# A change to a kernel

A Trainium2 kernel in raw Bass. Each change is traced through the code before it is run; then its result is given, and at the end why.

## The inputs

The reference program's inputs, by name, type and shape:

~~~text
x: float32 [4, 512, 128]
ctx_1024: float32 [4, 77, 128]
L0_ffn_gate_w: float32 [128, 8]
L0_ffn_bias: float32 [8]
L0_ffn_up_w: float32 [8, 128, 512]
L0_ffn_up_b: float32 [8, 512]
L0_ffn_down_w: float32 [8, 512, 128]
L0_ffn_down_b: float32 [8, 128]
L0_ffn_sw_up: float32 [128, 512]
L0_ffn_sb_up: float32 [512]
L0_ffn_sw_down: float32 [512, 128]
L0_ffn_sb_down: float32 [128]
~~~

## The kernel

This version passes the check below. Parts that the changes do not touch are left out, as marked.

~~~python
from contextlib import ExitStack
import concourse.bass as bass
from concourse import mybir
F32 = mybir.dt.float32
F16 = mybir.dt.float16
U32 = mybir.dt.uint32
ALU = mybir.AluOpType
ACT = mybir.ActivationFunctionType
AX_X = mybir.AxisListType.X
P = 128
B, S, H = 4, 512, 128
SMALL = 77
TILES = B * S // P
TPB = S // P
BLOCKS = 16
W = S // BLOCKS
STEPS = SMALL + BLOCKS - 1
LANES = B * BLOCKS
CHUNKS = 4
CHUNK = STEPS // CHUNKS
PAD = BLOCKS - 1
ROWS = SMALL + 2 * PAD
BIG = 1e30
EPS = 1e-5
E, TOP = 8, 2
I = 4 * H
NCH = I // P
SLOTS = 3
EXPERT_TILES = -(-((TOP * B * S + E * (P - 1)) // P) // SLOTS) * SLOTS
ROUNDS = EXPERT_TILES // SLOTS
WSCALE = 256.0
OUT_SCALE = 0.1
def build(nc, x, ctx_in, gate_w, gate_b, up_w, up_b, down_w, down_b, sw_up, sb_up, sw_down, sb_down, out):
    with ExitStack() as stack:
        def sb(name, shape, dt=F32):
            return stack.enter_context(nc.sbuf_tensor(name, shape, dt))
        def sem(name):
            return stack.enter_context(nc.semaphore(name))
        banks = [stack.enter_context(nc.psum_tensor(f"bank{i}", [P, 512], F32)) for i in range(8)]
        arena_a = sb("arena_a", [P, STEPS * (W + 1)])
        arena_b = sb("arena_b", [P, (STEPS + 1) * (W + 1)])
        arena_c = sb("arena_c", [P, STEPS * (W + 1)])
        arena_d = sb("arena_d", [P, STEPS * (W + 2)])
# ... lines 44 to 47 left out
        arena_e = sb("arena_e", [P, STEPS * W])
        arena_f = sb("arena_f", [P, STEPS * (W + 1)])
        arena_g = sb("arena_g", [P, (STEPS + 1) * (W + 1)])
        up = arena_e[0:LANES, :].rearrange("l (s w) -> l s w", w=W)
# ... lines 52 to 61 left out
        ident = sb("ident", [P, P])
# ... lines 63 to 78 left out
        up_hi = sb("up_hi", [P, (E + 1) * I], F16)
        up_lo = sb("up_lo", [P, (E + 1) * I], F16)
        down_hi = sb("down_hi", [P, (E + 1) * I], F16)
        down_lo = sb("down_lo", [P, (E + 1) * I], F16)
# ... lines 83 to 86 left out
        bias_ld = sb("bias_ld", [64, I])
        bias_hi = sb("bias_hi", [64, I], F16)
        bias_rows = sb("bias_rows", [P, I], F16)
        expert_sel = sb("expert_sel", [P, E * P], F16)
        sb_upT = sb("sb_upT", [P, NCH])
        down_b_all = sb("down_b_all", [E + 1, H])
        rank_key = sb("rank_key", [P, E])
# ... lines 94 to 106 left out
        before = sb("before", [P, P], F16)
        ones16 = sb("ones16", [P, P], F16)
        carry_on = sb("carry_on", [P, E, TILES])
        thresholds = sb("thresholds", [P, TILES])
        tile_no = sb("tile_no", [1, EXPERT_TILES])
        in_tile = sb("in_tile", [P, E, TILES])
        running = sb("running", [P, E, TILES])
        offset = sb("offset", [P, E, TILES])
        exceeds = sb("exceeds", [P, E, TILES])
        tiles_of = sb("tiles_of", [P, E])
        tiles_upto = sb("tiles_upto", [P, E])
        tiles_before = sb("tiles_before", [P, E])
# ... lines 119 to 123 left out
        tile_expert = sb("tile_expert", [1, EXPERT_TILES], U32)
        yT_hi = arena_a[:, 0:TILES * P // 2].bitcast(F16)
        yT_lo = arena_a[:, TILES * P // 2:TILES * P].bitcast(F16)
# ... lines 127 to 129 left out
        def within(arena, start, shape, dt=F32):
            n = 1
            for m in shape:
                n *= m
            n = n // 2 if dt == F16 else n
            view = arena[:, start:start + n]
            view = view.bitcast(F16) if dt == F16 else view
            names = " ".join("abc"[:len(shape)])
            sizes = dict(zip("abc", shape))
            return view.rearrange(f"p ({names}) -> p {names}", **sizes), start + n
        x_flat = x_sb[:].rearrange("p n d -> p (n d)")
        yT_flat = yT[:].rearrange("p b s -> p (b s)")
        total, at = within(x_flat, 0, (2, TPB, H))
        result, at = within(x_flat, at, (2, TPB, H))
        hid, at = within(yT_flat, 0, (SLOTS, I))
        x_row, at = within(yT_flat, at, (SLOTS, H))
        shared_hi, at = within(arena_e, 0, (2, NCH, S), F16)
        y_row, at = within(arena_e, at, (SLOTS, H))
        xT_hi, at = within(arena_e, at, (SLOTS, P), F16)
        xT_lo, at = within(arena_e, at, (SLOTS, P), F16)
        shared_lo, at = within(arena_f, 0, (2, NCH, S), F16)
        hid_hi, at = within(arena_f, at, (SLOTS, I), F16)
        hid_lo, at = within(arena_g, 0, (SLOTS, I), F16)
        shared_g, at = within(arena_g, at, (2, S))
        zeros = sb("zeros", [P, H])
        peak = sb("peak", [P, B, TPB])
        peak_eps = sb("peak_eps", [P, B, TPB])
        inv_peak = sb("inv_peak", [P, B, TPB])
        dist_dram = nc.dram_tensor("dist_dram", (B, ROWS, S), F32, kind="Internal")
        path_dram = nc.dram_tensor("path_dram", (B, ROWS, S), F32, kind="Internal")
        sorted_dram = nc.dram_tensor("sorted_dram", (EXPERT_TILES * P, H), F32, kind="Internal")
        expert_dram = nc.dram_tensor("expert_dram", (EXPERT_TILES * P, H), F32, kind="Internal")
        x_in = [sem(f"x_in{b}") for b in range(B)]
        ctx_ld = sem("ctx_ld")
        small_ld = sem("small_ld")
# ... lines 165 to 168 left out
        ffn_const_ready = sem("ffn_const_ready")
        pool_step = sem("pool_step")
# ... lines 171 to 219 left out
        gatesT_ready = sem("gatesT_ready")
        slots_ready = sem("slots_ready")
        table_ready = sem("table_ready")
        zeroed = sem("zeroed")
        scattered = sem("scattered")
        x_row_in = [sem(f"x_row_in{k}") for k in range(SLOTS)]
        xT_in_psum = sem("xT_in_psum")
        xT_hi_ready = sem("xT_hi_ready")
        xT_ready = sem("xT_ready")
        up_done = sem("up_done")
        gelu_done = sem("gelu_done")
        hid_hi_ready = sem("hid_hi_ready")
        hid_ready = sem("hid_ready")
        y_done = sem("y_done")
        y_row_ready = sem("y_row_ready")
        y_row_out = [sem(f"y_row_out{k}") for k in range(SLOTS)]
        s_up_done = sem("s_up_done")
# ... lines 237 to 245 left out
        out_done = [sem(f"out_done{i}") for i in range(2)]
        x_tiles = x.rearrange("b (n p) d -> b p n d", p=P)
        out_tiles = out.rearrange("b (n p) d -> b p n d", p=P)
        UP_BANK, XT_BANK, Y_BANK, S_UP_BANK, S_DOWN_BANK = 0, 3, 4, 5, 7
        def batch_tiles(b):
            return slice(b * TPB, (b + 1) * TPB)
        def skewed(dram, b, s0, s1):
            last = BLOCKS - 1
            return bass.AP(tensor=dram, offset=(b * ROWS + PAD + s0 - last) * S + last * W,
                           ap=[[S - W, BLOCKS], [S, s1 - s0], [1, W]])
        block = stack.enter_context(nc.Block())
        @block.sync
        def _(sp):
# ... lines 259 to 280 left out
            with nc.allow_non_contiguous_dma(reason="512 numbers, once"):
                sp.dma_start(sb_upT[:], sb_up.rearrange("(c p) -> p c", p=P)).then_inc(small_ld, 16)
            sp.wait_ge(ffn_const_ready, 1)
            sp.dma_start(sorted_dram.ap().rearrange("(j p) d -> p j d", p=P),
                         zeros[:].unsqueeze(1).to_broadcast([P, EXPERT_TILES, H])).then_inc(zeroed, 16)
            for e in range(E + 1):
                for m in range(2):
                    n = 2 * e + m
                    if n >= 2:
                        sp.wait_ge(halves_lo, n - 1)
                    if m == 0:
                        sp.dma_start(stage[:, 0, :], up_w[e] if e < E else sw_up).then_inc(stage_ld[0], 16)
                    else:
                        src = down_w[e] if e < E else sw_down
# ... lines 295 to 302 left out
            sp.wait_ge(path_out, 16 * B * CHUNKS)
            for b in range(B):
                sp.dma_start(path_rows[:, b, :], path_dram.ap()[b, PAD:PAD + SMALL, :]).then_inc(rows_in[b], 16)
            def load(j, k):
                sp.dma_start(x_row[:, k, :], sorted_dram.ap()[bass.ds(j * P, P), :]).then_inc(x_row_in[k], 16)
            def store(j, k):
                sp.wait_ge(y_row_ready, j + 1)
                sp.dma_start(expert_dram.ap()[bass.ds(j * P, P), :], y_row[:, k, :]).then_inc(y_row_out[k], 16)
            sp.wait_ge(scattered, 16 * TOP * TILES)
            for k in range(SLOTS):
                load(k, k)
            for k in range(SLOTS):
                sp.wait_ge(xT_in_psum, k + 1)
                load(SLOTS + k, k)
                if k == 2:
                    store(0, 0)
            with sp.Fori(1, ROUNDS - 1) as i:
                for k in range(SLOTS):
                    sp.wait_ge(xT_in_psum, i * SLOTS + (k + 1))
                    load(i * SLOTS + (k + SLOTS), k)
                    store(i * SLOTS + (k - 2), (k - 2) % SLOTS)
            for j in range(EXPERT_TILES - SLOTS - 2, EXPERT_TILES):
                store(j, j % SLOTS)
            for b in range(B):
                sp.wait_ge(result_ready, b + 1)
# ... lines 328 to 331 left out
        def _(pool):
            pool.memset(ident[:], 0.0).then_inc(pool_step, 1)
            pool.memset(ones[:], 1.0)
            pool.memset(eps[:], EPS)
# ... lines 336 to 353 left out
            pool.memset(before[:], 1.0)
            pool.memset(ones16[:], 1.0)
            pool.memset(carry_on[:], 1.0)
            pool.iota(thresholds[:], pattern=[[P, TILES]], base=0, channel_multiplier=0,
                      allow_small_or_imprecise_dtypes=True)
            pool.iota(tile_no[:], pattern=[[1, EXPERT_TILES]], base=0, channel_multiplier=0,
                      allow_small_or_imprecise_dtypes=True).then_inc(pool_step, 1)
            pool.wait_ge(pool_step, 3)
            pool.memset(carry_on[:, :, 0], 0.0)
            pool.affine_select(out=before[:], in_=before[:], compare_op=ALU.is_ge, fill=0.0, base=-1,
                               pattern=[[1, P]], channel_multiplier=-1)
            sel = expert_sel[:].rearrange("p (e t) -> p e t", e=E)
            pool.affine_select(out=sel, in_=sel, compare_op=ALU.not_equal, fill=1.0, base=0,
                               pattern=[[-1, E], [0, P]], channel_multiplier=1).then_inc(pool_step, 1)
            pool.wait_ge(pool_step, 4)
            pool.affine_select(out=sel, in_=sel, compare_op=ALU.not_equal, fill=1.0, base=-32,
                               pattern=[[-1, E], [0, P]], channel_multiplier=1).then_inc(ffn_const_ready, 1)
            pool.wait_ge(small_hi, 1)
            pool.tensor_tensor(bias_rows[32:32 + E, :], bias_ld[32:32 + E, :], bias_hi[32:32 + E, :], ALU.subtract
                               ).then_inc(pool_step, 1)
            pool.wait_ge(pool_step, 5)
            pool.tensor_tensor(gate_lo[:], gate_ld[:], gate_hi[:], ALU.subtract).then_inc(weights_ready, 1)
            for e in range(E + 1):
                cols = slice(e * I, (e + 1) * I)
                for m, (hi, lo) in enumerate(((up_hi, up_lo), (down_hi, down_lo))):
                    pool.wait_ge(halves_hi, 2 * e + m + 1)
                    pool.tensor_tensor(lo[:, cols], stage[:, m, :], hi[:, cols], ALU.subtract).then_inc(halves_lo, 1)
            pool.wait_ge(zeroed, 16)
            pool.wait_ge(slots_ready, 1)
            for t in range(TILES):
# ... lines 384 to 397 left out
        def _(act):
# ... lines 399 to 444 left out
            for b in range(B):
                act.activation(gatesT[:, b * S:(b + 1) * S], banks[b][0:E + 1, :], ACT.Copy).then_inc(gatesT_ready, 1)
            def shared_pair(q):
                for n in range(2 * q * NCH, (2 * q + 2) * NCH):
                    act.wait_ge(s_up_done, n + 1)
                    if n >= 2:
                        act.wait_ge(s_hid_ready, n - 1)
                    act.activation(shared_g[:, n % 2, :], banks[S_UP_BANK + n % 2][:], ACT.Gelu,
                                   bias=sb_upT[:, n % NCH:n % NCH + 1], scale=1.0 / WSCALE).then_inc(s_gelu_done, 1)
            def x_high(j, k):
                act.wait_ge(xT_in_psum, j + 1)
                act.activation(xT_hi[:, k, :], banks[XT_BANK][:, 0:P], ACT.Copy).then_inc(xT_hi_ready, 1)
            def gelu(j, k, first=False):
                act.wait_ge(up_done, j + 1)
                if not first:
                    act.wait_ge(hid_ready, j - 2)
                act.activation(hid[:, k, :], banks[UP_BANK + k][:], ACT.Gelu, scale=1.0 / WSCALE
                               ).then_inc(gelu_done, 1)
            def y_copy(j, k, i, first=False):
                act.wait_ge(y_done, j + 1)
                if not first:
                    act.wait_ge(y_row_out[k], i * 16)
                act.activation(y_row[:, k, :], banks[Y_BANK][:, 0:H], ACT.Copy).then_inc(y_row_ready, 1)
            shared_pair(0)
            x_high(0, 0)
            x_high(1, 1)
            for k in range(SLOTS):
                gelu(k, k, first=True)
                x_high(k + 2, (k + 2) % SLOTS)
                if k == 2:
                    y_copy(0, 0, 0, first=True)
            for j in range(SLOTS, 2 * SLOTS):
                gelu(j, j % SLOTS)
                x_high(j + 2, (j + 2) % SLOTS)
                y_copy(j - 2, (j - 2) % SLOTS, 1, first=(j - 2 < SLOTS))
            with act.Fori(2, ROUNDS - 1) as i:
                for k in range(SLOTS):
                    j = i * SLOTS + k
                    gelu(j, k)
                    x_high(j + 2, (k + 2) % SLOTS)
                    y_copy(j - 2, (k - 2) % SLOTS, i - 1 if k < 2 else i)
            for j in range(EXPERT_TILES - SLOTS, EXPERT_TILES + 2):
                if j < EXPERT_TILES:
                    gelu(j, j % SLOTS)
                if j + 2 < EXPERT_TILES:
                    x_high(j + 2, (j + 2) % SLOTS)
                y_copy(j - 2, (j - 2) % SLOTS, (j - 2) // SLOTS)
            shared_pair(1)
        @block.tensor
        def _(pe):
            pe.wait_ge(const_ready, 1)
            pe.wait_ge(ctx_ld, 16)
            for b in range(B):
                mm = pe.transpose(banks[7][:, b * SMALL:(b + 1) * SMALL], ctx_sb[:, b, :], ident[0:SMALL, 0:SMALL])
            mm.then_inc(ctxT_in_psum, 1)
            for b in range(B):
                for n in range(TPB):
# ... lines 502 to 537 left out
            for t in range(TILES):
                mm = pe.transpose(banks[t // TPB][0:E + 1, t % TPB * P:(t % TPB + 1) * P], gates[:, t, :], ident[:])
            mm.then_inc(gatesT_in_psum, 1)
            pe.wait_ge(halves_lo, 2 * (E + 1))
            pe.wait_ge(slots_ready, 1)
            def three_passes(o, a_hi, a_lo, b_hi, b_lo, start, stop):
                pe.matmul(o, a_hi, b_hi, start=start, stop=False)
                pe.matmul(o, a_hi, b_lo, start=False, stop=False)
                return pe.matmul(o, a_lo, b_hi, start=False, stop=stop)
            def shared_up(b):
                for c in range(NCH):
                    n = b * NCH + c
                    if n >= 2:
                        pe.wait_ge(s_gelu_done, n - 1)
                    w = slice(E * I + c * P, E * I + (c + 1) * P)
                    t = slice(b * S, (b + 1) * S)
                    three_passes(banks[S_UP_BANK + n % 2][:], up_hi[:, w], up_lo[:, w], yT_hi[:, t], yT_lo[:, t],
                                 True, True).then_inc(s_up_done, 1)
            def shared_down(b):
                pe.wait_ge(s_hid_ready, (b + 1) * NCH)
                pe.wait_ge(gatesT_ready, B)
                if b:
                    pe.wait_ge(acc_ready, b)
                for n in range(TPB):
                    o = banks[S_DOWN_BANK][:, n * H:(n + 1) * H]
                    t = b * TPB + n
                    pe.matmul(o, gatesT[:, t * P:(t + 1) * P], down_b_all[:], start=True, stop=False)
                    for c in range(NCH):
                        w = slice(E * I + c * P, E * I + (c + 1) * P)
                        h = slice(n * P, (n + 1) * P)
                        mm = three_passes(o, shared_hi[:, b % 2, c, h], shared_lo[:, b % 2, c, h],
                                          down_hi[:, w], down_lo[:, w], False, c == NCH - 1)
                mm.then_inc(s_down_done, 1)
            def shared_pair(q):
                for b in (2 * q, 2 * q + 1):
                    shared_up(b)
                for b in (2 * q, 2 * q + 1):
                    shared_down(b)
            def turn(j, k, r):
                pe.wait_ge(x_row_in[k], (r + 1) * 16)
                pe.transpose(banks[XT_BANK][:, 0:P], x_row[:, k, :], ident[:]).then_inc(xT_in_psum, 1)
            def expert(j):
                return pe.value_load(tile_expert[0:1, bass.ds(j, 1)], min_val=0, max_val=E - 1)
            def up(j, k, first=False):
                e = expert(j)
                pe.wait_ge(xT_ready, j + 1)
                if not first:
                    pe.wait_ge(gelu_done, j - 2)
                for c in range(NCH):
                    o = banks[UP_BANK + k][:, c * P:(c + 1) * P]
                    pe.matmul(o, bias_rows[:, c * P:(c + 1) * P], expert_sel[:, bass.ts(e, P)], start=True, stop=False)
                    w = bass.ds(e * I + c * P, P)
                    mm = three_passes(o, up_hi[:, w], up_lo[:, w], xT_hi[:, k, :], xT_lo[:, k, :], False, True)
                mm.then_inc(up_done, 1)
            def down(j, k, first=False):
                e = expert(j)
                pe.wait_ge(hid_ready, j + 1)
                if not first:
                    pe.wait_ge(y_row_ready, j)
                for c in range(NCH):
                    w = bass.ds(e * I + c * P, P)
                    h = slice(c * P, (c + 1) * P)
                    mm = three_passes(banks[Y_BANK][:, 0:H], hid_hi[:, k, h], hid_lo[:, k, h], down_hi[:, w],
                                      down_lo[:, w], c == 0, c == NCH - 1)
                mm.then_inc(y_done, 1)
            def later_turn(j, k, r):
                pe.wait_ge(xT_ready, j)
                turn(j, k, r)
            shared_pair(0)
            pe.wait_ge(table_ready, 1)
            turn(0, 0, 0)
            later_turn(1, 1, 0)
            for j in range(SLOTS):
                up(j, j, first=True)
                later_turn(j + 2, (j + 2) % SLOTS, (j + 2) // SLOTS)
                if j == 2:
                    down(0, 0, first=True)
            with pe.Fori(1, ROUNDS - 1) as i:
                for k in range(SLOTS):
                    j = i * SLOTS + k
                    up(j, k)
                    later_turn(j + 2, (k + 2) % SLOTS, i if k == 0 else i + 1)
                    down(j - 2, (k - 2) % SLOTS)
            for j in range(EXPERT_TILES - SLOTS, EXPERT_TILES + 2):
                if j < EXPERT_TILES:
                    up(j, j % SLOTS)
                if j + 2 < EXPERT_TILES:
                    later_turn(j + 2, (j + 2) % SLOTS, (j + 2) // SLOTS)
                down(j - 2, (j - 2) % SLOTS)
            shared_pair(1)
        @block.vector
        def _(dve):
            def norm_stats(src, b, stats_sem, var_sem):
                for n in range(b * TPB, (b + 1) * TPB):
                    ins = dve.bn_stats(stats[:, n, :], src[:, n, :])
                ins.then_inc(stats_sem, 1)
                dve.wait_ge(stats_sem, b + 1)
                for n in range(b * TPB, (b + 1) * TPB):
                    ins = dve.bn_aggr(mv[:, n, :], stats[:, n, :])
                ins.then_inc(var_sem, 1)
            def norm_apply(src, b, sd_sem, rstd_sem, y_sem):
                t = batch_tiles(b)
                dve.wait_ge(sd_sem, b + 1)
                dve.reciprocal(rstd[:, t], sd[:, t]).then_inc(rstd_sem, 1)
                dve.wait_ge(rstd_sem, b + 1)
                for n in range(b * TPB, (b + 1) * TPB):
                    ins = dve.tensor_scalar(y[:, n, :], src[:, n, :], mv[:, n, 0:1], rstd[:, n:n + 1],
                                            ALU.subtract, ALU.mult)
                    if y_sem is y_ready:
                        ins.then_inc(y_sem, 1)
                if y_sem is not y_ready:
                    ins.then_inc(y_sem, 1)
# ... lines 650 to 722 left out
            for b in range(B):
                dve.wait_ge(y2T_hi_ready, b + 1)
                dve.tensor_tensor(yT_lo[:, b * S:(b + 1) * S], banks[4 + b][:], yT_hi[:, b * S:(b + 1) * S],
                                  ALU.subtract).then_inc(y2T_lo_ready, 1)
            def per_tile(v):
                return v.unsqueeze(2).to_broadcast([P, TILES, E])
            def per_expert(v):
                return v.unsqueeze(1).to_broadcast([P, TILES, E])
            def each_tile(v):
                return v.unsqueeze(2).to_broadcast([P, E, TILES])
            steps = [0]
            def routed(ins):
                steps[0] += 1
                ins.then_inc(route, 1)
                dve.wait_ge(route, steps[0])
            dve.wait_ge(logits_in_psum, 1)
            dve.scalar_tensor_tensor(logits[:], banks[0][:, 0:TILES * E].rearrange("p (n e) -> p n e", e=E),
                                     1.0 / WSCALE, per_expert(gate_b_sb[:]), ALU.mult, ALU.add).then_inc(logits_ready, 1)
            dve.wait_ge(score_ready, 1)
            for k, sc in enumerate((score, score2)):
# ... lines 743 to 747 left out
                if k == 0:
                    routed(dve.scalar_tensor_tensor(score2[:], pick[:, 0], -4.0, score[:], ALU.mult, ALU.add))
            dve.tensor_tensor(picked[:], pick[:, 0], pick[:, 1], ALU.add).then_inc(picked_ready, 1)
            routed(dve.scalar_tensor_tensor(denom[:], top[:, 0, :], 1e-6, top[:, 1, :], ALU.add, ALU.add))
            routed(dve.reciprocal(denom[:], denom[:]))
# ... lines 753 to 756 left out
            routed(dve.tensor_tensor_scan(running[:].rearrange("p e n -> p (e n)"),
                                          carry_on[:].rearrange("p e n -> p (e n)"),
                                          in_tile[:].rearrange("p e n -> p (e n)"), 0.0, ALU.mult, ALU.add))
            routed(dve.tensor_tensor(exceeds[:], each_tile(running[:, :, TILES - 1]),
                                     thresholds[:].unsqueeze(1).to_broadcast([P, E, TILES]), ALU.is_gt))
            routed(dve.tensor_tensor(offset[:], running[:], in_tile[:], ALU.subtract))
            routed(dve.tensor_reduce(tiles_of[:], exceeds[:], AX_X, ALU.add))
            routed(dve.tensor_tensor_scan(tiles_upto[:], ones[:, 0:E], tiles_of[:], 0.0, ALU.mult, ALU.add))
            routed(dve.tensor_tensor(tiles_before[:], tiles_upto[:], tiles_of[:], ALU.subtract))
            routed(dve.scalar_tensor_tensor(offset[:], each_tile(tiles_before[:]), float(P), offset[:], ALU.mult, ALU.add))
            routed(dve.tensor_tensor(place[:], banks[4][:, 0:P].rearrange("p (n e) -> p n e", e=E),
                                     offset[:].rearrange("p e n -> p n e"), ALU.add))
            for k in range(TOP):
# ... lines 770 to 772 left out
            for k in range(TOP):
                routed(dve.scalar_tensor_tensor(part[:, k], pick[:, k], WSCALE, per_tile(weight[:, k, :]),
                                                ALU.mult, ALU.mult))
            dve.tensor_tensor(gates[:, :, 0:E], part[:, 0], part[:, 1], ALU.add).then_inc(gates_ready, 1)
            routed(dve.tensor_tensor(past[:], tiles_upto[0:1, :].unsqueeze(1).to_broadcast([1, EXPERT_TILES, E]),
                                     tile_no[:].unsqueeze(2).to_broadcast([1, EXPERT_TILES, E]), ALU.is_le))
            routed(dve.tensor_reduce(tile_expert_f[:], past[:], AX_X, ALU.add))
            dve.tensor_scalar(tile_expert[:], tile_expert_f[:], float(E - 1), None, ALU.min).then_inc(table_ready, 1)
            def shared_pair(q):
                for b in (2 * q, 2 * q + 1):
                    for c in range(NCH):
                        n = b * NCH + c
                        dve.wait_ge(s_gelu_done, n + 1)
                        if b >= 2:
                            dve.wait_ge(s_down_done, b - 1)
                        dve.tensor_copy(shared_hi[:, b % 2, c, :], shared_g[:, n % 2, :]).then_inc(s_hi_ready, 1)
                        dve.wait_ge(s_hi_ready, n + 1)
                        dve.tensor_tensor(shared_lo[:, b % 2, c, :], shared_g[:, n % 2, :], shared_hi[:, b % 2, c, :],
                                          ALU.subtract).then_inc(s_hid_ready, 1)
                for b in (2 * q, 2 * q + 1):
                    dve.wait_ge(s_down_done, b + 1)
                    dve.tensor_copy(acc[:, b * TPB * H:(b + 1) * TPB * H], banks[S_DOWN_BANK][:]).then_inc(acc_ready, 1)
            def x_low(j, k):
                dve.wait_ge(xT_hi_ready, j + 1)
                dve.tensor_tensor(xT_lo[:, k, :], banks[XT_BANK][:, 0:P], xT_hi[:, k, :], ALU.subtract
                                  ).then_inc(xT_ready, 1)
            def hidden_halves(j, k, first=False):
                dve.wait_ge(gelu_done, j + 1)
                if not first:
                    dve.wait_ge(y_done, j - 2)
                dve.tensor_copy(hid_hi[:, k, :], hid[:, k, :]).then_inc(hid_hi_ready, 1)
                dve.wait_ge(hid_hi_ready, j + 1)
                dve.tensor_tensor(hid_lo[:, k, :], hid[:, k, :], hid_hi[:, k, :], ALU.subtract).then_inc(hid_ready, 1)
            shared_pair(0)
            x_low(0, 0)
            x_low(1, 1)
            for j in range(SLOTS):
                hidden_halves(j, j, first=True)
                x_low(j + 2, (j + 2) % SLOTS)
            with dve.Fori(1, ROUNDS - 1) as i:
                for k in range(SLOTS):
                    hidden_halves(i * SLOTS + k, k)
                    x_low(i * SLOTS + (k + 2), (k + 2) % SLOTS)
            for j in range(EXPERT_TILES - SLOTS, EXPERT_TILES):
                hidden_halves(j, j % SLOTS)
                if j + 2 < EXPERT_TILES:
                    x_low(j + 2, (j + 2) % SLOTS)
            shared_pair(1)
            for b in range(B):
                tot, tsteps = total[:, b % 2], b * TOP * TPB
                dve.wait_ge(acc_ready, b + 1)
                dve.wait_ge(gather_in[b], 16 * TOP * TPB)
                for k in range(TOP):
                    if k:
# ... lines 827 to 849 left out
_INS = ["x", "ctx_1024"] + ["L0_ffn_" + n for n in ("gate_w", "bias", "up_w", "up_b", "down_w", "down_b",
                                                   "sw_up", "sb_up", "sw_down", "sb_down")]
def kernel(**inputs):
# ... lines 853 to 857 left out
    for name in _INS:
        a = np.ascontiguousarray(inputs[name])
        arrays[f"in_{name}"] = a
        args.append(nc.dram_tensor(f"in_{name}", a.shape, mybir.dt.from_np(a.dtype), kind="ExternalInput").ap())
    args.append(nc.dram_tensor("out_0", (B, S, H), F32, kind="ExternalOutput").ap())
# ... lines 863 to 866 left out
~~~

## The check

Each version is built for the chip and then run in the instruction-level simulator with its race detector on. The run must end, and the outputs must be finite and agree with the reference within bounds. A version can fail by a data race, a semaphore race, a deadlock, NaN or inf, wrong values, a read of memory that it has not written, or a refusal by the build. The simulator fills memory that was never written with NaN and refuses most reads of bytes that still belong to an earlier tile.

## Change 1, to the kernel above

~~~diff
--- before.py
+++ after.py
@@ -25,8 +25,12 @@
 E, TOP = 8, 2
 I = 4 * H
 NCH = I // P
-SLOTS = 3
-EXPERT_TILES = -(-((TOP * B * S + E * (P - 1)) // P) // SLOTS) * SLOTS
+SLOTS = 2
+HALVES = 2
+ET = 2 * P
+PARTS = ET // P
+TILES_EACH = B * S // ET
+EXPERT_TILES = -(-((TOP * B * S + E * (ET - 1)) // ET) // SLOTS) * SLOTS
 ROUNDS = EXPERT_TILES // SLOTS
 WSCALE = 256.0
 OUT_SCALE = 0.1
@@ -87,7 +91,7 @@
         bias_ld = sb("bias_ld", [64, I])
         bias_hi = sb("bias_hi", [64, I], F16)
         bias_rows = sb("bias_rows", [P, I], F16)
-        expert_sel = sb("expert_sel", [P, E * P], F16)
+        expert_sel = sb("expert_sel", [P, E * ET], F16)
         sb_upT = sb("sb_upT", [P, NCH])
         down_b_all = sb("down_b_all", [E + 1, H])
         rank_key = sb("rank_key", [P, E])
@@ -107,12 +111,12 @@
         before = sb("before", [P, P], F16)
         ones16 = sb("ones16", [P, P], F16)
         carry_on = sb("carry_on", [P, E, TILES])
-        thresholds = sb("thresholds", [P, TILES])
+        thresholds = sb("thresholds", [P, TILES_EACH])
         tile_no = sb("tile_no", [1, EXPERT_TILES])
         in_tile = sb("in_tile", [P, E, TILES])
         running = sb("running", [P, E, TILES])
         offset = sb("offset", [P, E, TILES])
-        exceeds = sb("exceeds", [P, E, TILES])
+        exceeds = sb("exceeds", [P, E, TILES_EACH])
         tiles_of = sb("tiles_of", [P, E])
         tiles_upto = sb("tiles_upto", [P, E])
         tiles_before = sb("tiles_before", [P, E])
@@ -141,15 +145,15 @@
         yT_flat = yT[:].rearrange("p b s -> p (b s)")
         total, at = within(x_flat, 0, (2, TPB, H))
         result, at = within(x_flat, at, (2, TPB, H))
-        hid, at = within(yT_flat, 0, (SLOTS, I))
-        x_row, at = within(yT_flat, at, (SLOTS, H))
+        hid, at = within(yT_flat, 0, (SLOTS, HALVES, I * PARTS // HALVES))
         shared_hi, at = within(arena_e, 0, (2, NCH, S), F16)
-        y_row, at = within(arena_e, at, (SLOTS, H))
-        xT_hi, at = within(arena_e, at, (SLOTS, P), F16)
-        xT_lo, at = within(arena_e, at, (SLOTS, P), F16)
+        y_row, at = within(arena_e, at, (SLOTS, PARTS, H))
+        xT_hi, at = within(arena_e, at, (SLOTS, ET), F16)
+        xT_lo, at = within(arena_a, TILES * P, (SLOTS, ET), F16)
         shared_lo, at = within(arena_f, 0, (2, NCH, S), F16)
-        hid_hi, at = within(arena_f, at, (SLOTS, I), F16)
-        hid_lo, at = within(arena_g, 0, (SLOTS, I), F16)
+        x_row, at = within(arena_f, at, (SLOTS, PARTS, H))
+        hid_hi, at = within(arena_d, TILES * H, (SLOTS, HALVES, I * PARTS // HALVES), F16)
+        hid_lo, at = within(arena_g, 0, (SLOTS, HALVES, I * PARTS // HALVES), F16)
         shared_g, at = within(arena_g, at, (2, S))
         zeros = sb("zeros", [P, H])
         peak = sb("peak", [P, B, TPB])
@@ -157,8 +161,8 @@
         inv_peak = sb("inv_peak", [P, B, TPB])
         dist_dram = nc.dram_tensor("dist_dram", (B, ROWS, S), F32, kind="Internal")
         path_dram = nc.dram_tensor("path_dram", (B, ROWS, S), F32, kind="Internal")
-        sorted_dram = nc.dram_tensor("sorted_dram", (EXPERT_TILES * P, H), F32, kind="Internal")
-        expert_dram = nc.dram_tensor("expert_dram", (EXPERT_TILES * P, H), F32, kind="Internal")
+        sorted_dram = nc.dram_tensor("sorted_dram", (EXPERT_TILES * ET, H), F32, kind="Internal")
+        expert_dram = nc.dram_tensor("expert_dram", (EXPERT_TILES * ET, H), F32, kind="Internal")
         x_in = [sem(f"x_in{b}") for b in range(B)]
         ctx_ld = sem("ctx_ld")
         small_ld = sem("small_ld")
@@ -246,7 +250,8 @@
         out_done = [sem(f"out_done{i}") for i in range(2)]
         x_tiles = x.rearrange("b (n p) d -> b p n d", p=P)
         out_tiles = out.rearrange("b (n p) d -> b p n d", p=P)
-        UP_BANK, XT_BANK, Y_BANK, S_UP_BANK, S_DOWN_BANK = 0, 3, 4, 5, 7
+        UP_BANK, XT_BANK, Y_BANK, S_UP_BANK, S_DOWN_BANK = 0, 4, 5, 6, 7
+        S_UP_BANKS = 6, 3
         def batch_tiles(b):
             return slice(b * TPB, (b + 1) * TPB)
         def skewed(dram, b, s0, s1):
@@ -282,7 +287,7 @@
                 sp.dma_start(sb_upT[:], sb_up.rearrange("(c p) -> p c", p=P)).then_inc(small_ld, 16)
             sp.wait_ge(ffn_const_ready, 1)
             sp.dma_start(sorted_dram.ap().rearrange("(j p) d -> p j d", p=P),
-                         zeros[:].unsqueeze(1).to_broadcast([P, EXPERT_TILES, H])).then_inc(zeroed, 16)
+                         zeros[:].unsqueeze(1).to_broadcast([P, EXPERT_TILES * PARTS, H])).then_inc(zeroed, 16)
             for e in range(E + 1):
                 for m in range(2):
                     n = 2 * e + m
@@ -303,25 +308,25 @@
             sp.wait_ge(path_out, 16 * B * CHUNKS)
             for b in range(B):
                 sp.dma_start(path_rows[:, b, :], path_dram.ap()[b, PAD:PAD + SMALL, :]).then_inc(rows_in[b], 16)
+            def rows(dram, j):
+                return dram.ap()[bass.ds(j * ET, ET), :].rearrange("(n p) d -> p n d", p=P)
             def load(j, k):
-                sp.dma_start(x_row[:, k, :], sorted_dram.ap()[bass.ds(j * P, P), :]).then_inc(x_row_in[k], 16)
+                sp.dma_start(x_row[:, k], rows(sorted_dram, j)).then_inc(x_row_in[k], 16)
             def store(j, k):
                 sp.wait_ge(y_row_ready, j + 1)
-                sp.dma_start(expert_dram.ap()[bass.ds(j * P, P), :], y_row[:, k, :]).then_inc(y_row_out[k], 16)
+                sp.dma_start(rows(expert_dram, j), y_row[:, k]).then_inc(y_row_out[k], 16)
             sp.wait_ge(scattered, 16 * TOP * TILES)
             for k in range(SLOTS):
                 load(k, k)
             for k in range(SLOTS):
                 sp.wait_ge(xT_in_psum, k + 1)
                 load(SLOTS + k, k)
-                if k == 2:
-                    store(0, 0)
             with sp.Fori(1, ROUNDS - 1) as i:
                 for k in range(SLOTS):
                     sp.wait_ge(xT_in_psum, i * SLOTS + (k + 1))
                     load(i * SLOTS + (k + SLOTS), k)
-                    store(i * SLOTS + (k - 2), (k - 2) % SLOTS)
-            for j in range(EXPERT_TILES - SLOTS - 2, EXPERT_TILES):
+                    store(i * SLOTS + (k - SLOTS), k)
+            for j in range(EXPERT_TILES - 2 * SLOTS, EXPERT_TILES):
                 store(j, j % SLOTS)
             for b in range(B):
                 sp.wait_ge(result_ready, b + 1)
@@ -354,7 +359,7 @@
             pool.memset(before[:], 1.0)
             pool.memset(ones16[:], 1.0)
             pool.memset(carry_on[:], 1.0)
-            pool.iota(thresholds[:], pattern=[[P, TILES]], base=0, channel_multiplier=0,
+            pool.iota(thresholds[:], pattern=[[ET, TILES_EACH]], base=0, channel_multiplier=0,
                       allow_small_or_imprecise_dtypes=True)
             pool.iota(tile_no[:], pattern=[[1, EXPERT_TILES]], base=0, channel_multiplier=0,
                       allow_small_or_imprecise_dtypes=True).then_inc(pool_step, 1)
@@ -364,10 +369,10 @@
                                pattern=[[1, P]], channel_multiplier=-1)
             sel = expert_sel[:].rearrange("p (e t) -> p e t", e=E)
             pool.affine_select(out=sel, in_=sel, compare_op=ALU.not_equal, fill=1.0, base=0,
-                               pattern=[[-1, E], [0, P]], channel_multiplier=1).then_inc(pool_step, 1)
+                               pattern=[[-1, E], [0, ET]], channel_multiplier=1).then_inc(pool_step, 1)
             pool.wait_ge(pool_step, 4)
             pool.affine_select(out=sel, in_=sel, compare_op=ALU.not_equal, fill=1.0, base=-32,
-                               pattern=[[-1, E], [0, P]], channel_multiplier=1).then_inc(ffn_const_ready, 1)
+                               pattern=[[-1, E], [0, ET]], channel_multiplier=1).then_inc(ffn_const_ready, 1)
             pool.wait_ge(small_hi, 1)
             pool.tensor_tensor(bias_rows[32:32 + E, :], bias_ld[32:32 + E, :], bias_hi[32:32 + E, :], ALU.subtract
                                ).then_inc(pool_step, 1)
@@ -449,46 +454,46 @@
                     act.wait_ge(s_up_done, n + 1)
                     if n >= 2:
                         act.wait_ge(s_hid_ready, n - 1)
-                    act.activation(shared_g[:, n % 2, :], banks[S_UP_BANK + n % 2][:], ACT.Gelu,
+                    act.activation(shared_g[:, n % 2, :], banks[S_UP_BANKS[n % 2]][:], ACT.Gelu,
                                    bias=sb_upT[:, n % NCH:n % NCH + 1], scale=1.0 / WSCALE).then_inc(s_gelu_done, 1)
             def x_high(j, k):
                 act.wait_ge(xT_in_psum, j + 1)
-                act.activation(xT_hi[:, k, :], banks[XT_BANK][:, 0:P], ACT.Copy).then_inc(xT_hi_ready, 1)
+                act.activation(xT_hi[:, k, :], banks[XT_BANK][:, 0:ET], ACT.Copy).then_inc(xT_hi_ready, 1)
             def gelu(j, k, first=False):
-                act.wait_ge(up_done, j + 1)
-                if not first:
-                    act.wait_ge(hid_ready, j - 2)
-                act.activation(hid[:, k, :], banks[UP_BANK + k][:], ACT.Gelu, scale=1.0 / WSCALE
-                               ).then_inc(gelu_done, 1)
+                for m in range(HALVES):
+                    act.wait_ge(up_done, j * HALVES + (m + 1))
+                    if not first:
+                        act.wait_ge(hid_ready, j * HALVES + (m + 1 - SLOTS * HALVES))
+                    act.activation(hid[:, k, m, :], banks[UP_BANK + HALVES * k + m][:], ACT.Gelu, scale=1.0 / WSCALE
+                                   ).then_inc(gelu_done, 1)
             def y_copy(j, k, i, first=False):
                 act.wait_ge(y_done, j + 1)
                 if not first:
                     act.wait_ge(y_row_out[k], i * 16)
-                act.activation(y_row[:, k, :], banks[Y_BANK][:, 0:H], ACT.Copy).then_inc(y_row_ready, 1)
+                act.activation(y_row[:, k].rearrange("p n d -> p (n d)"), banks[Y_BANK][:, 0:PARTS * H], ACT.Copy
+                               ).then_inc(y_row_ready, 1)
             shared_pair(0)
-            x_high(0, 0)
-            x_high(1, 1)
+            for k in range(SLOTS):
+                x_high(k, k)
             for k in range(SLOTS):
                 gelu(k, k, first=True)
-                x_high(k + 2, (k + 2) % SLOTS)
-                if k == 2:
-                    y_copy(0, 0, 0, first=True)
-            for j in range(SLOTS, 2 * SLOTS):
-                gelu(j, j % SLOTS)
-                x_high(j + 2, (j + 2) % SLOTS)
-                y_copy(j - 2, (j - 2) % SLOTS, 1, first=(j - 2 < SLOTS))
+                x_high(k + SLOTS, k)
+            for k in range(SLOTS):
+                y_copy(k, k, 0, first=True)
+                gelu(SLOTS + k, k)
+                x_high(2 * SLOTS + k, k)
             with act.Fori(2, ROUNDS - 1) as i:
                 for k in range(SLOTS):
                     j = i * SLOTS + k
+                    y_copy(j - SLOTS, k, i - 1)
                     gelu(j, k)
-                    x_high(j + 2, (k + 2) % SLOTS)
-                    y_copy(j - 2, (k - 2) % SLOTS, i - 1 if k < 2 else i)
-            for j in range(EXPERT_TILES - SLOTS, EXPERT_TILES + 2):
-                if j < EXPERT_TILES:
-                    gelu(j, j % SLOTS)
-                if j + 2 < EXPERT_TILES:
-                    x_high(j + 2, (j + 2) % SLOTS)
-                y_copy(j - 2, (j - 2) % SLOTS, (j - 2) // SLOTS)
+                    x_high(j + SLOTS, k)
+            for k in range(SLOTS):
+                j = EXPERT_TILES - SLOTS + k
+                y_copy(j - SLOTS, k, ROUNDS - 2)
+                gelu(j, k)
+            for k in range(SLOTS):
+                y_copy(EXPERT_TILES - SLOTS + k, k, ROUNDS - 1)
             shared_pair(1)
         @block.tensor
         def _(pe):
@@ -547,15 +552,16 @@
             def shared_up(b):
                 for c in range(NCH):
                     n = b * NCH + c
+                    if n == 1:
+                        pe.wait_ge(gatesT_ready, B)
                     if n >= 2:
                         pe.wait_ge(s_gelu_done, n - 1)
                     w = slice(E * I + c * P, E * I + (c + 1) * P)
                     t = slice(b * S, (b + 1) * S)
-                    three_passes(banks[S_UP_BANK + n % 2][:], up_hi[:, w], up_lo[:, w], yT_hi[:, t], yT_lo[:, t],
+                    three_passes(banks[S_UP_BANKS[n % 2]][:], up_hi[:, w], up_lo[:, w], yT_hi[:, t], yT_lo[:, t],
                                  True, True).then_inc(s_up_done, 1)
             def shared_down(b):
                 pe.wait_ge(s_hid_ready, (b + 1) * NCH)
-                pe.wait_ge(gatesT_ready, B)
                 if b:
                     pe.wait_ge(acc_ready, b)
                 for n in range(TPB):
@@ -573,57 +579,64 @@
                     shared_up(b)
                 for b in (2 * q, 2 * q + 1):
                     shared_down(b)
-            def turn(j, k, r):
+            expert_reg = [pe.alloc_register(f"expert{k}") for k in range(SLOTS)]
+            def turn(j, k, r, first=False):
                 pe.wait_ge(x_row_in[k], (r + 1) * 16)
-                pe.transpose(banks[XT_BANK][:, 0:P], x_row[:, k, :], ident[:]).then_inc(xT_in_psum, 1)
-            def expert(j):
-                return pe.value_load(tile_expert[0:1, bass.ds(j, 1)], min_val=0, max_val=E - 1)
+                if not first:
+                    pe.wait_ge(xT_ready, j)
+                for n in range(PARTS):
+                    mm = pe.transpose(banks[XT_BANK][:, n * P:(n + 1) * P], x_row[:, k, n, :], ident[:])
+                mm.then_inc(xT_in_psum, 1)
             def up(j, k, first=False):
-                e = expert(j)
+                pe.reg_load(expert_reg[k], tile_expert[0:1, bass.ds(j, 1)])
+                e = pe.snap(expert_reg[k], min_val=0, max_val=E - 1)
                 pe.wait_ge(xT_ready, j + 1)
-                if not first:
-                    pe.wait_ge(gelu_done, j - 2)
-                for c in range(NCH):
-                    o = banks[UP_BANK + k][:, c * P:(c + 1) * P]
-                    pe.matmul(o, bias_rows[:, c * P:(c + 1) * P], expert_sel[:, bass.ts(e, P)], start=True, stop=False)
-                    w = bass.ds(e * I + c * P, P)
-                    mm = three_passes(o, up_hi[:, w], up_lo[:, w], xT_hi[:, k, :], xT_lo[:, k, :], False, True)
-                mm.then_inc(up_done, 1)
+                for m in range(HALVES):
+                    if not first:
+                        pe.wait_ge(gelu_done, j * HALVES + (m + 1 - SLOTS * HALVES))
+                    for q in range(NCH // HALVES):
+                        c = m * (NCH // HALVES) + q
+                        o = banks[UP_BANK + HALVES * k + m][:, q * ET:(q + 1) * ET]
+                        pe.matmul(o, bias_rows[:, c * P:(c + 1) * P], expert_sel[:, bass.ts(e, ET)],
+                                  start=True, stop=False)
+                        w = bass.ds(e * I + c * P, P)
+                        mm = three_passes(o, up_hi[:, w], up_lo[:, w], xT_hi[:, k, :], xT_lo[:, k, :], False, True)
+                    mm.then_inc(up_done, 1)
             def down(j, k, first=False):
-                e = expert(j)
-                pe.wait_ge(hid_ready, j + 1)
+                e = pe.snap(expert_reg[k], min_val=0, max_val=E - 1)
+                pe.wait_ge(hid_ready, j * HALVES + HALVES)
                 if not first:
                     pe.wait_ge(y_row_ready, j)
-                for c in range(NCH):
-                    w = bass.ds(e * I + c * P, P)
-                    h = slice(c * P, (c + 1) * P)
-                    mm = three_passes(banks[Y_BANK][:, 0:H], hid_hi[:, k, h], hid_lo[:, k, h], down_hi[:, w],
-                                      down_lo[:, w], c == 0, c == NCH - 1)
+                for n in range(PARTS):
+                    for c in range(NCH):
+                        w = bass.ds(e * I + c * P, P)
+                        m, q = c // (NCH // HALVES), c % (NCH // HALVES)
+                        h = slice(q * ET + n * P, q * ET + (n + 1) * P)
+                        mm = three_passes(banks[Y_BANK][:, n * H:(n + 1) * H], hid_hi[:, k, m, h], hid_lo[:, k, m, h],
+                                          down_hi[:, w], down_lo[:, w], c == 0, c == NCH - 1)
                 mm.then_inc(y_done, 1)
-            def later_turn(j, k, r):
-                pe.wait_ge(xT_ready, j)
-                turn(j, k, r)
             shared_pair(0)
             pe.wait_ge(table_ready, 1)
-            turn(0, 0, 0)
-            later_turn(1, 1, 0)
-            for j in range(SLOTS):
-                up(j, j, first=True)
-                later_turn(j + 2, (j + 2) % SLOTS, (j + 2) // SLOTS)
-                if j == 2:
-                    down(0, 0, first=True)
-            with pe.Fori(1, ROUNDS - 1) as i:
+            for k in range(SLOTS):
+                turn(k, k, 0, first=(k == 0))
+            for k in range(SLOTS):
+                up(k, k, first=True)
+                turn(SLOTS + k, k, 1)
+            for k in range(SLOTS):
+                down(k, k, first=(k == 0))
+                up(SLOTS + k, k)
+                turn(2 * SLOTS + k, k, 2)
+            with pe.Fori(2, ROUNDS - 1) as i:
                 for k in range(SLOTS):
                     j = i * SLOTS + k
+                    down(j - SLOTS, k)
                     up(j, k)
-                    later_turn(j + 2, (k + 2) % SLOTS, i if k == 0 else i + 1)
-                    down(j - 2, (k - 2) % SLOTS)
-            for j in range(EXPERT_TILES - SLOTS, EXPERT_TILES + 2):
-                if j < EXPERT_TILES:
-                    up(j, j % SLOTS)
-                if j + 2 < EXPERT_TILES:
-                    later_turn(j + 2, (j + 2) % SLOTS, (j + 2) // SLOTS)
-                down(j - 2, (j - 2) % SLOTS)
+                    turn(j + SLOTS, k, i + 1)
+            for k in range(SLOTS):
+                down(EXPERT_TILES - 2 * SLOTS + k, k)
+                up(EXPERT_TILES - SLOTS + k, k)
+            for k in range(SLOTS):
+                down(EXPERT_TILES - SLOTS + k, k)
             shared_pair(1)
         @block.vector
         def _(dve):
@@ -728,8 +741,8 @@
                 return v.unsqueeze(2).to_broadcast([P, TILES, E])
             def per_expert(v):
                 return v.unsqueeze(1).to_broadcast([P, TILES, E])
-            def each_tile(v):
-                return v.unsqueeze(2).to_broadcast([P, E, TILES])
+            def each_tile(v, n=TILES):
+                return v.unsqueeze(2).to_broadcast([P, E, n])
             steps = [0]
             def routed(ins):
                 steps[0] += 1
@@ -757,13 +770,13 @@
             routed(dve.tensor_tensor_scan(running[:].rearrange("p e n -> p (e n)"),
                                           carry_on[:].rearrange("p e n -> p (e n)"),
                                           in_tile[:].rearrange("p e n -> p (e n)"), 0.0, ALU.mult, ALU.add))
-            routed(dve.tensor_tensor(exceeds[:], each_tile(running[:, :, TILES - 1]),
-                                     thresholds[:].unsqueeze(1).to_broadcast([P, E, TILES]), ALU.is_gt))
+            routed(dve.tensor_tensor(exceeds[:], each_tile(running[:, :, TILES - 1], TILES_EACH),
+                                     thresholds[:].unsqueeze(1).to_broadcast([P, E, TILES_EACH]), ALU.is_gt))
             routed(dve.tensor_tensor(offset[:], running[:], in_tile[:], ALU.subtract))
             routed(dve.tensor_reduce(tiles_of[:], exceeds[:], AX_X, ALU.add))
             routed(dve.tensor_tensor_scan(tiles_upto[:], ones[:, 0:E], tiles_of[:], 0.0, ALU.mult, ALU.add))
             routed(dve.tensor_tensor(tiles_before[:], tiles_upto[:], tiles_of[:], ALU.subtract))
-            routed(dve.scalar_tensor_tensor(offset[:], each_tile(tiles_before[:]), float(P), offset[:], ALU.mult, ALU.add))
+            routed(dve.scalar_tensor_tensor(offset[:], each_tile(tiles_before[:]), float(ET), offset[:], ALU.mult, ALU.add))
             routed(dve.tensor_tensor(place[:], banks[4][:, 0:P].rearrange("p (n e) -> p n e", e=E),
                                      offset[:].rearrange("p e n -> p n e"), ALU.add))
             for k in range(TOP):
@@ -794,29 +807,29 @@
                     dve.tensor_copy(acc[:, b * TPB * H:(b + 1) * TPB * H], banks[S_DOWN_BANK][:]).then_inc(acc_ready, 1)
             def x_low(j, k):
                 dve.wait_ge(xT_hi_ready, j + 1)
-                dve.tensor_tensor(xT_lo[:, k, :], banks[XT_BANK][:, 0:P], xT_hi[:, k, :], ALU.subtract
+                dve.tensor_tensor(xT_lo[:, k, :], banks[XT_BANK][:, 0:ET], xT_hi[:, k, :], ALU.subtract
                                   ).then_inc(xT_ready, 1)
             def hidden_halves(j, k, first=False):
-                dve.wait_ge(gelu_done, j + 1)
-                if not first:
-                    dve.wait_ge(y_done, j - 2)
-                dve.tensor_copy(hid_hi[:, k, :], hid[:, k, :]).then_inc(hid_hi_ready, 1)
-                dve.wait_ge(hid_hi_ready, j + 1)
-                dve.tensor_tensor(hid_lo[:, k, :], hid[:, k, :], hid_hi[:, k, :], ALU.subtract).then_inc(hid_ready, 1)
+                for m in range(HALVES):
+                    dve.wait_ge(gelu_done, j * HALVES + (m + 1))
+                    if m == 0 and not first:
+                        dve.wait_ge(y_done, j - 1)
+                    dve.tensor_copy(hid_hi[:, k, m, :], hid[:, k, m, :]).then_inc(hid_hi_ready, 1)
+                    dve.wait_ge(hid_hi_ready, j * HALVES + (m + 1))
+                    dve.tensor_tensor(hid_lo[:, k, m, :], hid[:, k, m, :], hid_hi[:, k, m, :], ALU.subtract
+                                      ).then_inc(hid_ready, 1)
             shared_pair(0)
-            x_low(0, 0)
-            x_low(1, 1)
-            for j in range(SLOTS):
-                hidden_halves(j, j, first=True)
-                x_low(j + 2, (j + 2) % SLOTS)
+            for k in range(SLOTS):
+                x_low(k, k)
+            for k in range(SLOTS):
+                hidden_halves(k, k, first=True)
+                x_low(SLOTS + k, k)
             with dve.Fori(1, ROUNDS - 1) as i:
                 for k in range(SLOTS):
                     hidden_halves(i * SLOTS + k, k)
-                    x_low(i * SLOTS + (k + 2), (k + 2) % SLOTS)
-            for j in range(EXPERT_TILES - SLOTS, EXPERT_TILES):
-                hidden_halves(j, j % SLOTS)
-                if j + 2 < EXPERT_TILES:
-                    x_low(j + 2, (j + 2) % SLOTS)
+                    x_low(i * SLOTS + (k + SLOTS), k)
+            for k in range(SLOTS):
+                hidden_halves(EXPERT_TILES - SLOTS + k, k)
             shared_pair(1)
             for b in range(B):
                 tot, tsteps = total[:, b % 2], b * TOP * TPB
~~~

### Trace

1. The diff, in order.
 - Constants: SLOTS 2, HALVES 2, ET 256, PARTS 2, TILES_EACH 8; EXPERT_TILES and ROUNDS follow.
 - `expert_sel`, `thresholds`, `exceeds` resized.
 - Views: `hid`, `x_row`, `y_row`, `xT_hi`, `xT_lo`, `hid_hi`, `hid_lo` resized or moved between arenas a, d, e, f, g and `yT`.
 - `sorted_dram`, `expert_dram` sized by ET; zero fill follows.
 - Banks: UP 0..3, XT 4, Y 5, shared up 6 and 3, shared down 7.
 - SP: `rows`, loads, stores, loop bounds.
 - Pool: iota and selector patterns.
 - ACT: `gelu` by halves, `x_high`, `y_copy`, new order.
 - PE: `gatesT_ready` wait moved, `expert_reg`, `turn`, `up`, `down`, new order.
 - DVE: routing widths, `x_low`, `hidden_halves`, new order.

2. Constants. (4096 + 8*255)//256 = 6136//256 = 23, rounded up to 24, so ROUNDS = 12. The sum of ceil(n_e/256) is at most 23, so 24 tiles hold all rows. One token chooses an expert at most once, so n_e is at most 2048 and the thresholds 0..1792 (8 of them) suffice. `float(ET)` scales `tiles_before`, matching the new tile size. `each_tile(..., TILES_EACH)` gives [P,8,8], the shape of `exceeds`; the other use keeps n=TILES for `offset`.

3. Views, in fp32 columns. W=32, STEPS=92.
 - `hid`: 2*2*512 = 2048, exactly the B*S of `yT`.
 - arena_e (2944): `shared_hi` to 2048, `y_row` to 2560, `xT_hi` to 2816.
 - arena_a (3036): `yT_lo` ends at 2048, `xT_lo` takes 2048..2304.
 - arena_f (3036): `shared_lo` to 2048, `x_row` to 2560.
 - arena_d (3128): `hid_hi` 2048..3072.
 - arena_g (3069): `hid_lo` to 1024, `shared_g` to 2048.
 The variable `at` is restarted for arenas a, d and g, and each continuation follows its own arena. All fit and are disjoint among printed views. Aliases in lines 127 to 129 are left out; the offset TILES*H steps past a 2048-column view in arena_d, but which view is not printed.

4. Does the SP load into arena_f race with earlier arena users? SP waits `scattered` 16*TOP*TILES, and the scatters follow `slots_ready`, which comes after routing on DVE. The path phase feeds that routing through `path_out`. On the printed lines this closes.

5. SBUF growth: `expert_sel` +2048 bytes; `exceeds` -256, `thresholds` -32, and the tables sized by EXPERT_TILES shrink. The total cannot be formed and the growth is small.

6. Banks before the experts. Could shared up at n=1 overwrite bank 3 while ACT copies the transposed gates for b=3 out of it? `if n == 1: pe.wait_ge(gatesT_ready, B)` stands before that matmul. The same wait covers `gatesT` reads in `shared_down` and banks 0..2 for `up(0)` and `up(1)`, because the PE queue runs in order. ACT's four copies depend on `gatesT_in_psum`, incremented earlier by PE, so there is no cycle. Bank 4 was last read by the DVE `place` op; `turn(0)` follows `table_ready`, later on DVE.

7. Bank 3 is also the up bank of k=1, m=1. Before `up(1)`, `shared_down(1)` waited `s_hid_ready` 8, which implies `s_gelu_done` 8, so n=7 has been read. After the experts, n=9 writes bank 3: `down(23)` waited `hid_ready` 48, hence the gelu of tile 23 half 1 has finished.

8. Loop ranges. Fori's end is exclusive, as the old tail starting at tile 36 with ROUNDS 13 shows. PE: turns 0..5, ups 0..3, downs 0,1; i=2..10 gives downs 2..19, ups 4..21, turns 6..23; tail downs 20,21 with ups 22,23, then downs 22,23. ACT: y_copies 0,1; 2..19; 20,21; 22,23; x_high ends at 23. DVE: x_low 0..3, then 4..23; halves 0..23. SP: loads 0..3, then 4..23; stores 0..19, then 20..23. All counts are 24.

9. Deadlock trace, first trips. PE: turn0, turn1, up0, turn2, up1, turn3, down0, up2, turn4, down1, up3, turn5.
 - turn4 needs load 4, issued after `xT_in_psum` 3 with no store before it.
 - load 5 follows store(0), which needs y_copy(0), after down0: already passed.
 - ACT runs y_copy0, gelu2, x_high4, y_copy1, matching down0, up2, turn4, down1.
 - DVE halves(2) waits `y_done` 1 and gelu of tile 2: both come earlier in PE order than turn4. turn5 needs x_low(4), right after halves(2).
 Middle, i=5 k=0, j=10: down(8) waits `hid_ready` 18 and `y_row_ready` 8; y_copy(8) waits `y_row_out[0]` 64, stores of tiles 0,2,4,6. Store 6 follows load 10 in SP's i=4, needing `xT_in_psum` 9. Closed. Last: y_copy(22) waits 176 = 11 stores. Closed.

10. Overwrites. `up(j)` half m waits `gelu_done` 2j+m-3, the same half of tile j-2. `gelu` waits `hid_ready` 2j+m-3, likewise. `hidden_halves` waits `y_done` j-1, so down(j-2) is finished for both halves; testing only at m==0 is enough. `x_high(j)` has no wait on `up(j-2)` by name, but `xT_in_psum` j+1 comes from turn(j), issued after up(j-2); the Trainium skill states that matmuls complete in program order. `turn(j)` waits `xT_ready` j before reusing bank 4. Y bank: `down(j)` waits `y_row_ready` j.

11. Semaphore sharing. Load j+2 on `x_row_in[k]` is issued only after turn(j), whose own wait consumed the previous 16, so increments never mix. Each store on `y_row_out[k]` follows a y_copy that waited for the previous one.

12. Accumulation. In bank Y, part n=1 starts with `start=True` and clears written-bits of the whole bank (the Trainium skill's PSUM page), but part n=0's group ended already; only bits are cleared. The up bank's q=0 and q=1 groups are sequential in the same way. Outputs are 256 columns, within one bank.

13. Layout. Token n*128+p lies in `x_row[p,k,n]`, transposes to column n*P+p; hidden chunk c=2m+q lands at bank m, column q*ET+token. `h = q*ET + n*P` picks it, output goes to `n*H`, and the store's `(n p) d -> p n d` inverts it. Zero fill: 24*256/128 = 48 = EXPERT_TILES*PARTS.

14. Registers. Is the expert stale in `down`? Slot k: up(j-2,k) loads, down(j-2,k) snaps before up(j,k) reloads, in prologue, loop and tail. The snap is taken afresh, so no cached value is used. `tile_expert` is read after `table_ready`. Two registers are added to per-use values of about the old number (8 ups and 8 downs against 18); the limit is not printed.

15. Left out: lines 384 to 397 hold scatter and gather, whose bounds and final waits cannot be checked; nothing printed contradicts them.

16. Forecast: no printed line yields a fault. The riskiest new access is shared up writing bank 3 at n=1, closed by `pe.wait_ge(gatesT_ready, B)`; next is register reuse across the loop edge, closed by the down-before-up order. The remaining doubt lies in unseen aliases and register limits. The version is expected to pass.

Verdict before the run: it passes the check (chance of passing: 80 in 100).

### Result

The version passed the check.

## Why change 1 passed

A near version failed with a data race:

~~~text
PsumBankConflict: PSUM bank conflict (core 0): Activation READ(bank3) and the earlier PE WRITE(bank3) both use PSUM bank 3, partitions 0-31, and nothing orders them: the earlier instruction is PE instruction #129 and engine Activation is only synchronized with PE instructions through #126.
Prior Instruction I-1005 :  PE Matmult out=[dt.float32@bank3_set:[[512, 128], [1, 512]]] in=[dt.float16@arena_a_set:[[6072, 128], [1, 512]], dt.float16@up_lo_set+4096:[[4608, 128], [1, 128]]] start_tensor_calc=False stop_tensor_calc=True tile_size=(128, 128) tile_position=(0, 0)  update:S[s_up_done]++1
[cut]
~~~

From that version to this one:

~~~diff
--- before.py
+++ after.py
@@ -252,5 +252,5 @@
         out_tiles = out.rearrange("b (n p) d -> b p n d", p=P)
         UP_BANK, XT_BANK, Y_BANK, S_UP_BANK, S_DOWN_BANK = 0, 4, 5, 6, 7
-        S_UP_BANKS = 3, 6
+        S_UP_BANKS = 6, 3
         def batch_tiles(b):
             return slice(b * TPB, (b + 1) * TPB)
@@ -553,4 +553,6 @@
                 for c in range(NCH):
                     n = b * NCH + c
+                    if n == 1:
+                        pe.wait_ge(gatesT_ready, B)
                     if n >= 2:
                         pe.wait_ge(s_gelu_done, n - 1)
@@ -561,5 +563,4 @@
             def shared_down(b):
                 pe.wait_ge(s_hid_ready, (b + 1) * NCH)
-                pe.wait_ge(gatesT_ready, B)
                 if b:
                     pe.wait_ge(acc_ready, b)
~~~

The easiest place to break was bank 3. ACT copies transposed gates out of `banks[b][0:E + 1, :]` for b = 0..3, and shared up now also uses bank 3. The order holds because `S_UP_BANKS = 6, 3` sends n = 0 to bank 6, which those copies never read, and `if n == 1: pe.wait_ge(gatesT_ready, B)` stands before the first write of bank 3. That wait also covers later reads of `gatesT` and the `up` writes to banks 0 to 2, so its removal from `shared_down` costs nothing.

The near version had `3, 6` and no such wait in `shared_up`. Its message names a PE write of bank 3 with `up_lo_set+4096`, which is E*I, so c = 0. It also has moving columns from the start of `arena_a_set` and `s_up_done`: the third pass of n = 0. PE #129 is past #126, the last that Activation was synchronized with. The message is cut before it names the read; it is likely the b = 3 gate copy.

The earlier kernel put shared up in banks 5 and 6, and bank 3 was first rewritten by `turn`, after the wait in `shared_down`.

The rule, from the message and the Trainium skill's PSUM page: two engines on one bank and quadrant must be ordered.

The trace in hindsight. The forecast was right. Step 6 decided it: it asks whether shared up at n=1 could overwrite bank 3 under ACT's copy for b=3, and closes that with the wait that the near version lacked there. Step 7 closes the later uses of bank 3 by `up(1)` and n=9.



Step 4 rests partly on left-out lines: the increment of `slots_ready` and the link from `path_out` to routing are not printed. In step 6 ACT's wait on `gatesT_in_psum` is also left out. Steps 3 and 15 mark their own gaps.

The result settles, for the simulator, the doubts about aliases in the left-out lines, the scatter and gather bounds, and the PE register count. None of that was run on a chip.

To carry over. When a change moves PSUM banks between phases, find for each reassigned bank the last read by another engine in the earlier phase, and check that a wait covering it stands before the first new write, not merely before a later consumer.
